# A change to a kernel

A Trainium2 kernel in Tile for eight cores. Each change is traced through the code before it is run; then its result is given, and at the end why.

## The inputs

From the reference program:

~~~python
kernel_name = 'mk_sandwich_d1_jaxref_r4_0dc602'
_drawn_inputs = setup_float32
def setup_float32(seed: int=0):
    np.random.seed(seed)
    _w = jnp.asarray
    def _L0_attn_setup():
        import jax, jax.numpy as jnp
        import numpy as np
        D_MODEL = 256
        NUM_HEADS = 16
        D_K = D_MODEL // NUM_HEADS
        B, S = (4, 512)
        key = jax.random.key(0)
        k1, k2, k3 = jax.random.split(key, 3)
        x = jax.random.normal(k1, (B, S, D_MODEL), dtype=jnp.float32)
        w_qkv = jax.random.normal(k2, (3, NUM_HEADS, D_K, D_MODEL), dtype=jnp.float32) / np.sqrt(D_MODEL)
        w_o = jax.random.normal(k3, (D_MODEL, D_MODEL), dtype=jnp.float32) / np.sqrt(D_MODEL)
        return {'x': x, 'w_qkv': w_qkv, 'w_o': w_o}
    _L0_attn_in = _L0_attn_setup()
    def _L0_ffn_setup():
        import jax, jax.numpy as jnp
        import numpy as np
        D_MODEL, D_FF, RANK = (256, 1024, 64)
        B, S = (4, 1024)
        key = jax.random.key(0)
        ks = jax.random.split(key, 7)
        return {'x': jax.random.normal(ks[0], (B, S, D_MODEL), dtype=jnp.float32), 'U1': jax.random.normal(ks[1], (D_MODEL, RANK), dtype=jnp.float32) * 0.02, 'V1': jax.random.normal(ks[2], (RANK, D_FF), dtype=jnp.float32) * 0.02, 'b1': jnp.zeros((D_FF,), dtype=jnp.float32), 'U2': jax.random.normal(ks[3], (D_FF, RANK), dtype=jnp.float32) * 0.02, 'V2': jax.random.normal(ks[4], (RANK, D_MODEL), dtype=jnp.float32) * 0.02, 'b2': jnp.zeros((D_MODEL,), dtype=jnp.float32)}
    _L0_ffn_in = _L0_ffn_setup()
    _d = {'L0_attn_x': _L0_attn_in['x'], 'L0_attn_w_qkv': _L0_attn_in['w_qkv'], 'L0_attn_w_o': _L0_attn_in['w_o'], 'L0_ffn_U1': _L0_ffn_in['U1'], 'L0_ffn_V1': _L0_ffn_in['V1'], 'L0_ffn_b1': _L0_ffn_in['b1'], 'L0_ffn_U2': _L0_ffn_in['U2'], 'L0_ffn_V2': _L0_ffn_in['V2'], 'L0_ffn_b2': _L0_ffn_in['b2']}
    _x0 = _d['L0_attn_x']
    _d['L0_attn_x'] = jax.random.normal(jax.random.fold_in(jax.random.key(0), 1), (8, 1024, 256), dtype=_x0.dtype)
    del _x0
    return _d
def setup_float32(seed=0):
    import zlib
    import numpy as np
    out = dict(_drawn_inputs(seed))
    spreads = {'L0_ffn_b1': (0.0, 0.1), 'L0_ffn_b2': (0.0, 0.1)}
    factors = {'L0_ffn_U1': 3.59, 'L0_ffn_V1': 3.605}
    for name, (base, spread) in spreads.items():
        noise = np.random.default_rng([zlib.crc32(name.encode()), seed]).standard_normal(out[name].shape)
        drawn = base * np.exp(spread * noise) if base else spread * noise
        out[name] = jnp.asarray(drawn.astype(out[name].dtype))
    for name, factor in factors.items():
        out[name] = (out[name] * factor).astype(out[name].dtype)
    return out
def setup_inputs():
    return {k: jnp.asarray(v).astype(jnp.bfloat16) for k, v in setup_float32(0).items()}
~~~

## The kernel

This version passes the check below.

~~~python
from contextlib import ExitStack
from concourse import mybir
from concourse.libnrt import ArmIdentity
from concourse.kernels.custom_comms.operand import get_peer_info
import concourse.bass as bass
from concourse.masks import make_identity
FP = mybir.dt.float32
BF = mybir.dt.bfloat16
AF = mybir.ActivationFunctionType
ALU = mybir.AluOpType
AX = mybir.AxisListType
EPS = 1e-5
SAFE = 4 * 60.0
NCH = 4
ENG = [mybir.EngineType.PE, mybir.EngineType.Activation, mybir.EngineType.DVE, mybir.EngineType.Pool]
CW = 256
def input_shard_spec():
    return {"L0_attn_x": (("core_a", "core_b", "hbm"), None, None)}
def kernel(tc, ins, outs):
    nc = tc.nc
    out = outs[0]
    x_d = ins["L0_attn_x"][0].rearrange("(c t p) m -> c p t m", c=NCH, p=128)
    wqkv_d = ins["L0_attn_w_qkv"].rearrange("q h k m -> (q h k) m").rearrange("(r p) m -> p r m", p=128)
    with tc.sbuf_pool(name="const", bufs=1) as cp, \
         tc.sbuf_pool(name="work", bufs=2) as wp, \
         tc.sbuf_pool(name="ptp", bufs=8) as ptp, tc.sbuf_pool(name="gsp", bufs=3) as gp_, \
         tc.psum_pool(name="psp", bufs=1) as psp:
        def bank(b, n=1, dt=FP):
            t = psp.tile([128, 512 * n], FP, name=f"bank{b}_{n}", offset=2048 * b)
            return t[:] if dt == FP else t[:].bitcast(dt)
        pair_n = [0]
        def pair():
            pair_n[0] += 1
            return 2 * ((pair_n[0] - 1) % 3)
        def ms(dt=FP):
            return bank(7, 1, dt)
        xs = [cp.tile([128, 2, 256], BF, name=f"x{c}") for c in range(NCH)]
        wq_sb = cp.tile([128, 6, 256], BF, name="wq_sb")
        wo_sb = cp.tile([128, 2, 256], BF, name="wo_sb")
        u1 = cp.tile([128, 2, 64], BF, name="u1")
        v1 = cp.tile([128, 1024], BF, name="v1")
        u2 = cp.tile([128, 8, 64], BF, name="u2")
        v2 = cp.tile([128, 256], BF, name="v2")
        v2c = cp.tile([128, 1, 256], BF, name="v2c")
        nc.sync.dma_start(out=xs[0][:], in_=x_d[0])
        nc.gpsimd.memset(v1[64:128, :], 0.0)
        nc.gpsimd.memset(v2[64:128, :], 0.0)
        nc.scalar.dma_start(out=wq_sb[:], in_=wqkv_d)
        for c in range(1, NCH):
            nc.sync.dma_start(out=xs[c][:], in_=x_d[c])
        nc.sync.dma_start(out=wo_sb[:], in_=ins["L0_attn_w_o"].rearrange("(r p) d -> p r d", p=128))
        nc.sync.dma_start(out=u1[:], in_=ins["L0_ffn_U1"].rearrange("(c p) r -> p c r", p=128))
        nc.sync.dma_start(out=v1[0:64, :], in_=ins["L0_ffn_V1"][:, :])
        nc.sync.dma_start(out=v1[64:65, :], in_=ins["L0_ffn_b1"][:].unsqueeze(0))
        nc.sync.dma_start(out=u2[:], in_=ins["L0_ffn_U2"].rearrange("(c p) r -> p c r", p=128))
        nc.sync.dma_start(out=v2[0:64, :], in_=ins["L0_ffn_V2"][:, :])
        nc.sync.dma_start(out=v2[64:65, :], in_=ins["L0_ffn_b2"][:].unsqueeze(0))
        warm = cp.tile([128, 512], BF, name="warm")
        ident = cp.tile([128, 128], BF, name="ident")
        nhalf = cp.tile([128, 2], FP, name="nhalf")
        par = cp.tile([128, 2], FP, name="par")
        ind = cp.tile([128, 8], FP, name="ind")
        big = cp.tile([128, NCH, 2, 2], FP, name="big")
        flag = cp.tile([1, 1], mybir.dt.int32, name="flag")
        wT = cp.tile([128, 3, 2, 256], BF, name="wT")
        woT = cp.tile([128, 2, 256], BF, name="woT")
        va = cp.tile([128, 8, 16, 17], BF, name="va")
        xT = [cp.tile([128, 2, CW], BF, name=f"xT{c}") for c in range(NCH)]
        qs = [cp.tile([128, 2, CW], BF, name=f"qs{c}") for c in range(NCH)]
        qp2 = [cp.tile([128, 2, 8, CW], BF, name=f"qp{c}") for c in range(2)]
        qp = [qp2[c % 2] for c in range(NCH)]
        kT = [cp.tile([128, 2, CW], BF, name=f"kT{c}") for c in range(NCH)]
        x1 = [cp.tile([128, 2, 256], FP, name=f"x1_{c}") for c in range(NCH)]
        res = [cp.tile([128, 256], BF, name=f"res{i}") for i in range(8)]
        pT1 = [cp.tile([128, CW], BF, name=f"pT1_{c}") for c in range(5)]
        low = cp.tile([128, 128], FP, name="low")
        lowT = cp.tile([128, 128], FP, name="lowT")
        identf = cp.tile([128, 128], FP, name="identf")
        ones8 = cp.tile([8, 128], FP, name="ones8")
        qf = [cp.tile([128, 128], BF, name=f"qf{i}") for i in range(8)]
        every = [cp.tile([128, 8, 256], BF, name=f"ev{i}") for i in range(8)]
        def stats(src, tag, split=False):
            k = len(src)
            st = wp.tile([128, 2, 6], FP, name="st" + tag)
            mv = wp.tile([128, 2, 2], FP, name="mv" + tag)
            rs = wp.tile([128, 2], FP, name="rs" + tag)
            for t in range(k):
                nc.vector.bn_stats(st[:, t, :], src[t])
            def rest():
                for t in range(k):
                    nc.vector.bn_aggr(mv[:, t, :], st[:, t, :])
                ve = wp.tile([128, 2], FP, name="ve" + tag)
                nc.vector.tensor_scalar(ve[:, 0:k], mv[:, 0:k, 1], EPS, None, op0=ALU.add)
                nc.gpsimd.tensor_tensor(rs[:, 0:k], ve[:, 0:k], nhalf[:, 0:k], op=ALU.pow)
                return mv, rs
            return rest if split else rest()
        def ln_T(src, dst, tag, split=False):
            k = len(src)
            if split:
                rest = stats(src, tag, True)
                yield -1
                mv, rs = rest()
            else:
                mv, rs = stats(src, tag)
            yield -2
            xn = wp.tile([128, 2, 256], BF, name="xn" + tag)
            for t in range(k):
                nc.vector.tensor_scalar(xn[:, t, :], src[t], mv[:, t, 0:1], rs[:, t:t + 1],
                                        op0=ALU.subtract, op1=ALU.mult)
            yield 1
            to_T([xn[:, t, :] for t in range(k)], dst)
            yield 2
        def to_T(src, dst):
            k = len(src)
            ps = ms(BF)[:, 0:256 * k].rearrange("p (a q) -> p a q", a=2)
            for mc in range(2):
                for t in range(k):
                    nc.tensor.transpose(ps[:, mc, t * 128:(t + 1) * 128], src[t][:, mc * 128:(mc + 1) * 128], ident[:])
            nc.vector.tensor_copy(dst, ps)
        def wtrans(i):
            ps = bank(pair(), 1, BF)
            for r in range(2):
                for mc in range(2):
                    nc.tensor.transpose(ps[:, mc * 256 + r * 128:mc * 256 + r * 128 + 128],
                                        wq_sb[:, 2 * i + r, mc * 128:(mc + 1) * 128], ident[:])
            dst = wT[:, i, :, :].rearrange("p c d -> p (c d)")
            return lambda: nc.scalar.copy(dst, ps[:, 0:512])
        def pad_op(eng, c, s_, b, T):
            eng.tensor_scalar(qp[c][32 * s_:32 * s_ + 32, T, 2 * s_ + b, :], qs[c][32 * s_:32 * s_ + 32, T, :],
                              par[32 * s_:32 * s_ + 32, b:b + 1], None, op0=ALU.mult)
        def qk_mm(c, qk, T, dst):
            for mc in range(2):
                nc.tensor.matmul(dst, lhsT=wT[:, qk, mc, T * 128:(T + 1) * 128], rhs=xT[c][:, mc, :], start=(mc == 0), stop=(mc == 1))
        def prep0():
            src = [xs[0][:, t, :] for t in range(2)]
            mv, rs = stats(src, "z")
            yield
            xn = wp.tile([128, 2, 256], BF, name="xnz")
            for t in range(2):
                nc.vector.tensor_scalar(xn[:, t, :], src[t], mv[:, t, 0:1], rs[:, t:t + 1], op0=ALU.subtract, op1=ALU.mult)
            yield
            to_T([xn[:, t, :] for t in range(2)], xT[0][:])
            yield
            pb, pk = pair(), pair()
            q0, q1 = bank(pb)[:, 0:256], bank(pb + 1)[:, 0:256]
            k0, k1 = bank(pk)[:, 0:256], bank(pk + 1)[:, 0:256]
            qk_mm(0, 0, 0, q0)
            qk_mm(0, 1, 0, k0)
            qk_mm(0, 0, 1, q1)
            qk_mm(0, 1, 1, k1)
            nc.vector.tensor_copy(qs[0][:, 0, :], q0)
            nc.scalar.copy(kT[0][:, 0, :], k0)
            for j in range(8):
                if j < 6:
                    pad_op(nc.vector, 0, j // 2, j % 2, 0)
                else:
                    nc.scalar.activation(qp[0][96:128, 0, j, :], q0[96:128, :], AF.Copy, scale=par[96:128, j % 2:j % 2 + 1])
            nc.scalar.copy(kT[0][:, 1, :], k1)
            nc.vector.tensor_copy(qs[0][:, 1, :], q1)
            yield
            for j in range(8):
                pad_op(nc.vector, 0, j // 2, j % 2, 1)
                if j == 2:
                    yield
            yield
        def v_gen(c):
            ps = ms().rearrange("p (t d) -> p t d", t=2)
            for t in range(2):
                for mc in range(2):
                    nc.tensor.matmul(ps[:, t, :], lhsT=xT[c][:, mc, t * 128:(t + 1) * 128], rhs=wT[:, 2, mc, :],
                                     start=(mc == 0), stop=(mc == 1))
            nc.vector.tensor_copy(va[:, 2 * c:2 * c + 2, :, 0:16], ps.rearrange("p t (h d) -> p t h d", d=16))
            yield 2
        def prep(c):
            yield from ln_T([xs[c][:, t, :] for t in range(2)], xT[c], "a", c == 1)
            pb = pair()
            ps = [bank(pb + qk).rearrange("p (t q) -> p t q", t=2) for qk in range(2)]
            for T in range(2):
                qk_mm(c, 0, T, ps[0][:, T, :])
            nc.vector.tensor_copy(qs[c][:], ps[0])
            yield 1
            for T in range(2):
                qk_mm(c, 1, T, ps[1][:, T, :])
            nc.vector.tensor_copy(kT[c][:], ps[1])
            yield -1
            largest(c)
            while c >= 2 and now[0] + 2 < last_S[2 * c - 3]:
                yield -1
            if c == 1:
                for s_ in range(4):
                    for b in range(2):
                        pad_op(nc.vector, c, s_, b, slice(0, 2))
            else:
                for h in range(8):
                    nc.sync.dma_start(out=qp[c][16 * h:16 * h + 16, :, h, :], in_=qs[c][16 * h:16 * h + 16, :, :])
            yield 1
            yield from v_gen(c)
        def largest(c):
            for j, t in enumerate((qs[c], kT[c])):
                nc.vector.tensor_reduce(big[:, c, j, :], t[:], op=ALU.max, axis=AX.X, apply_absolute_value=True)
        def guard():
            bm = wp.tile([128, 2, 2], FP, name="bm")
            pr = wp.tile([128, 2], FP, name="pr")
            nc.vector.tensor_reduce(bm[:], big[:].rearrange("p c j t -> p j t c"), op=ALU.max, axis=AX.X)
            nc.vector.tensor_tensor(pr[:], bm[:, 0, :], bm[:, 1, :], op=ALU.mult)
            ps = ms()[0:1, 0:16]
            for T in range(2):
                nc.tensor.matmul(ps[:, 8 * T:8 * T + 8], lhsT=pr[:, T:T + 1], rhs=ind[:], start=True, stop=True)
            tb = wp.tile([1, 1], FP, name="tb")
            nc.vector.tensor_reduce(tb[:], ps, op=ALU.max, axis=AX.X)
            nc.vector.tensor_scalar(flag[:], tb[:], SAFE, None, op0=ALU.is_gt)
            yield 2
        def exact(i):
            c, o = i // 2, 128 * (i % 2)
            if i % 2 == 0:
                for T in range(2):
                    nc.vector.tensor_tensor(qp[c][:, T, :, :], qs[c][:, T, :].unsqueeze(1).to_broadcast([128, 8, CW]),
                                            ind[:].unsqueeze(2).to_broadcast([128, 8, CW]), op=ALU.mult)
            mx = wp.tile([128, 16], FP, name="mx")
            for T in range(2):
                for h in range(8):
                    sc = bank(hp[2], 2)
                    for kb in range(i + 1):
                        nc.tensor.matmul(sc[:, kb * 128:kb * 128 + 128], lhsT=qp[c][:, T, h, o:o + 128],
                                         rhs=kT[kb // 2][:, T, (kb % 2) * 128:(kb % 2) * 128 + 128], start=True, stop=True)
                    nc.vector.tensor_tensor(sc[:, i * 128:i * 128 + 128], sc[:, i * 128:i * 128 + 128], low[:], op=ALU.add)
                    nc.vector.tensor_reduce(mx[:, T * 8 + h:T * 8 + h + 1], sc[:, 0:i * 128 + 128], op=ALU.max, axis=AX.X, negate=True)
            mps = ms()[0:8, 0:256].rearrange("p (t q) -> p t q", t=2)
            for T in range(2):
                nc.tensor.transpose(mps[:, T, :], mx[:, 8 * T:8 * T + 8], identf[:])
            mp = wp.tile([8, 2, 8, 128], FP, name="mp")
            for T in range(2):
                nc.vector.tensor_tensor(mp[:, T, :, :], mps[:, T, :].unsqueeze(1).to_broadcast([8, 8, 128]),
                                        identf[0:8, 0:8].unsqueeze(2).to_broadcast([8, 8, 128]), op=ALU.mult)
            av = bank(6)[:, 0:272].rearrange("p (h d) -> p h d", d=17)
            for T in range(2):
                for kb in range(i + 1):
                    sc = bank(hp[2], 2).rearrange("p (h q) -> p h q", h=8)
                    for b in range(2):
                        nc.tensor.matmul(sc[:, 4 * b:4 * b + 4, :], lhsT=kT[kb // 2][:, T, (kb % 2) * 128:(kb % 2) * 128 + 128],
                                         rhs=qp[c][:, T, 4 * b:4 * b + 4, o:o + 128], start=True, stop=False)
                        nc.tensor.matmul(sc[:, 4 * b:4 * b + 4, :], lhsT=ones8[:], rhs=mp[:, T, 4 * b:4 * b + 4, :], start=False, stop=True)
                    pt = ptp.tile([128, 8, 128], BF, name="pt")
                    if kb == i:
                        nc.vector.tensor_tensor(sc, sc, lowT[:].unsqueeze(1).to_broadcast([128, 8, 128]), op=ALU.add)
                    nc.scalar.activation(pt[:], sc, AF.Exp, scale=0.25)
                    for hh in range(8):
                        nc.tensor.matmul(av[:, T * 8 + hh, :], lhsT=pt[:, hh, :], rhs=va[:, kb, T * 8 + hh, :],
                                         start=(T == 0 and kb == 0 and hh == 0), stop=(T == 1 and kb == i), skip_group_check=True)
            normalise(i, av)
        def fallback():
            nc.gpsimd.memset(low[:], 0.0)
            nc.gpsimd.affine_select(out=lowT[:], in_=low[:], pattern=[[1, 128]], base=0, channel_multiplier=-1,
                                    compare_op=ALU.is_ge, fill=-1e30)
            nc.gpsimd.affine_select(out=low[:], in_=low[:], pattern=[[-1, 128]], base=0, channel_multiplier=1,
                                    compare_op=ALU.is_ge, fill=-1e30)
            nc.gpsimd.memset(ones8[:], 1.0)
            make_identity(nc, identf[:])
            for i in range(8):
                exact(i)
            for p in range(4):
                for _ in post(p):
                    pass
            for i in range(2):
                H(i, fst[i])
        def normalise(i, av):
            p = piece_of[i]
            t = pieces[p].index(i)
            rc = wp.tile([128, 16], FP, name="rc")
            nc.vector.reciprocal(rc[:], av[:, :, 16])
            nc.vector.tensor_tensor(st_at[p][:, t, :].rearrange("p (h d) -> p h d", d=16), av[:, :, 0:16],
                                    rc[:].unsqueeze(2).to_broadcast([128, 16, 16]), op=ALU.mult)
        def wo_prep():
            ps = ms(BF)[:, 0:512].rearrange("p (a b) -> p a b", a=2)
            for r in range(2):
                for dc in range(2):
                    nc.tensor.transpose(ps[:, dc, r * 128:(r + 1) * 128], wo_sb[:, r, dc * 128:(dc + 1) * 128], ident[:])
            centre(woT, ps, 128, 2)
            yield 2
        def centre(dst, src, p, k):
            st = wp.tile([128, 2, 6], FP, name="stw")
            mv = wp.tile([128, 2, 2], FP, name="mvw")
            for j in range(k):
                nc.vector.bn_stats(st[0:p, j, :], src[:, j, :])
            for j in range(k):
                nc.vector.bn_aggr(mv[0:p, j, :], st[0:p, j, :])
            for j in range(k):
                nc.vector.tensor_scalar(dst[:, j, :], src[:, j, :], mv[0:p, j, 0:1], None, op0=ALU.subtract)
        def v2_prep():
            centre(v2c, v2[:].unsqueeze(1), 128, 1)
            yield 1
        units = [(0, 0, 0), (1, 0, 1), (1, 0, 0), (0, 1, 0), (1, 1, 1), (1, 1, 0)]
        for i in range(2, 8):
            units += [(i, 0, i), (i, 1, i)] + [(i, T, kb) for T in range(2) for kb in range(i)]
        N = len(units)
        a_order = [0, 3, 1, 2, 4, 5] + list(range(6, N))
        first_of, last_of, last_S = {}, {}, {}
        for n in a_order:
            first_of.setdefault(units[n][0], n)
            last_of[units[n][0]] = n
            last_S[units[n][0]] = max(n, last_S.get(units[n][0], 0))
        pieces = [(0, 1), (2, 3), (4, 5), (6,), (7,)]
        piece_of = {i: k for k, p in enumerate(pieces) for i in p}
        st_sc, st_pt, st_av, st_at = {}, {}, {}, {}
        def S(n):
            i, T, kb = units[n]
            sc = bank(pair(), 2).rearrange("p (h q) -> p h q", h=8)
            st_sc[n] = sc
            kk = kT[kb // 2][:, T, (kb % 2) * 128:(kb % 2) * 128 + 128]
            for b in range(2):
                nc.tensor.matmul(sc[:, 4 * b:4 * b + 4, :], lhsT=kk, rhs=qp[i // 2][:, T, 4 * b:4 * b + 4, (i % 2) * 128:(i % 2) * 128 + 128],
                                 start=True, stop=True)
        def E(n):
            i, T, kb = units[n]
            sc = st_sc.pop(n)
            pt = ptp.tile([128, 8, 128], BF, name="pt")
            st_pt[n] = pt
            nc.scalar.activation(pt[:], sc, AF.Exp, scale=0.25)
            if kb == i:
                nc.gpsimd.affine_select(out=pt[:], in_=pt[:], pattern=[[0, 8], [1, 128]],
                                        base=0, channel_multiplier=-1, compare_op=ALU.is_ge, fill=0.0)
        def A(n):
            i, T, kb = units[n]
            pt = st_pt.pop(n)
            first, last = n == first_of[i], n == last_of[i]
            if first:
                st_av[i] = bank(6)[:, 0:272].rearrange("p (h d) -> p h d", d=17)
            av = st_av[i]
            for hh in range(8):
                nc.tensor.matmul(av[:, T * 8 + hh, :], lhsT=pt[:, hh, :], rhs=va[:, kb, T * 8 + hh, :],
                                 start=(first and hh == 0), stop=last, skip_group_check=True)
            if last:
                p = piece_of[i]
                t = pieces[p].index(i)
                if t == 0:
                    st_at[p] = cp.tile([128, 2, 256], BF, name=f"at{p}")
                normalise(i, av)
                if t == len(pieces[p]) - 1:
                    add(post(p), 0 if p == 4 else 2)
        def tok(tile_list, p):
            return [tile_list[i // 2][:, i % 2, :] for i in pieces[p]]
        def post(p):
            k = len(pieces[p])
            W = 128 * k
            at = st_at[p]
            nc.gpsimd.memset(pT1[p][64:128, 0:W], 1.0)
            for i in pieces[p]:
                nc.gpsimd.memset(qf[i][64:128, :], 1.0)
            aT = wp.tile([128, 2, CW], BF, name="aT")
            to_T([at[:, t, :] for t in range(k)], aT[:, :, 0:W])
            yield 2
            ps = ms().rearrange("p (t m) -> p t m", t=2)
            for t in range(k):
                for dc in range(2):
                    nc.tensor.matmul(ps[:, t, :], lhsT=aT[:, dc, t * 128:(t + 1) * 128], rhs=woT[:, dc, :],
                                     start=(dc == 0), stop=(dc == 1))
            mv, rs = stats([ps[:, t, :] for t in range(k)], "b")
            yield ("hold", -2)
            xr, x1r = tok(xs, p), tok(x1, p)
            for t in range(k):
                nc.vector.scalar_tensor_tensor(x1r[t], ps[:, t, :], rs[:, t:t + 1], xr[t], op0=ALU.mult, op1=ALU.add)
            yield -1
            hT = wp.tile([128, 2, CW], BF, name="hT")
            yield from ln_T(x1r, hT[:, :, 0:W], "c")
            pp = ms()[0:64, 0:W]
            for mc in range(2):
                nc.tensor.matmul(pp, lhsT=u1[:, mc, :], rhs=hT[:, mc, 0:W], start=(mc == 0), stop=(mc == 1))
            nc.vector.tensor_copy(pT1[p][0:64, 0:W], pp)
            yield 1
        gst, fst = {}, {}
        def H(i, ph=None):
            ph = bank(pairH(i), 2) if ph is None else ph
            p = piece_of[i]
            o = 128 * pieces[p].index(i)
            for f in range(8):
                nc.tensor.matmul(ph[:, f * 128:(f + 1) * 128], lhsT=v1[:, f * 128:(f + 1) * 128], rhs=pT1[p][:, o:o + 128], start=True, stop=True)
            fst[i] = ph
        def G(i):
            gst[i] = gp_.tile([128, 8, 128], BF, name="gs")
            nc.scalar.activation(gst[i][:], fst[i].rearrange("p (f q) -> p f q", f=8), AF.Gelu_apprx_tanh)
        def Q(i):
            pq = bank(6)[0:64, 0:128]
            for f in range(8):
                nc.tensor.matmul(pq, lhsT=u2[:, f, :], rhs=gst[i][:, f, :], start=(f == 0), stop=(f == 7))
            nc.vector.tensor_copy(qf[i][0:64, :], pq)
        def F(i):
            ps = bank(hp[2] + i % 2)[:, 0:256]
            nc.tensor.matmul(ps, lhsT=qf[i][:], rhs=v2c[:, 0, :], start=True, stop=True)
            fst[i] = ps, stats([ps], f"d{i % 2}")[1]
        def O(i):
            ps, rs = fst[i]
            nc.vector.scalar_tensor_tensor(res[i][:], ps, rs[:, 0:1], x1[i // 2][:, i % 2, :], op0=ALU.mult, op1=ALU.add)
            send(i)
        def pairH(i):
            return hp[i % 2]
        bg = []
        now = [0]
        held = []
        def add(gen, d=0, front=False, pe=True):
            e = [now[0] + d, gen, pe]
            bg.insert(0, e) if front else bg.append(e)
            return e
        def advance(e):
            try:
                r = next(e[1])
            except StopIteration:
                if e in bg:
                    bg.remove(e)
                return False
            if isinstance(r, tuple):
                held.append(e)
                r = r[1]
            e[0] = now[0] + abs(r)
            e[2] = r > 0
            return True
        def step(force=False, pe=True):
            for e in held or list(bg):
                if force or e[0] <= now[0] and (pe or not e[2]):
                    if e in held:
                        held.remove(e)
                    if advance(e):
                        return
        def finish(e):
            while held:
                advance(held.pop())
            while advance(e):
                while held:
                    advance(held.pop())
        with ExitStack() as tail, tc.manual_schedule(engines=set(ENG)):
            nc.vector.memset(warm[:], 0.0)
            make_identity(nc, ident[:])
            nc.gpsimd.memset(nhalf[:], -0.5)
            nc.vector.memset(qp[0][:, 0, :, :], 0.0)
            nc.gpsimd.memset(qp[0][:, 1, :, :], 0.0)
            wps = bank(6)
            def heat(k):
                for _ in range(k):
                    nc.tensor.matmul(wps, lhsT=warm[:, 0:128], rhs=warm[:], start=True, stop=True)
            heat(9)
            nc.vector.tensor_reduce(par[:], ident[:].rearrange("p (s b d) -> p b s d", b=2, d=16), op=ALU.add, axis=AX.XY)
            nc.vector.tensor_reduce(ind[:], ident[:].rearrange("p (h d) -> p h d", d=16), op=ALU.add, axis=AX.X)
            p0 = prep0()
            next(p0)
            wt = [wtrans(i) for i in range(3)]
            wt[0]()
            wt[1]()
            next(p0)
            pe = {1: add(prep(1), 0, False, False)}
            step(True)
            next(p0)
            step(True)
            heat(2)
            next(p0)
            wt[2]()
            step(True)
            S(0)
            nc.gpsimd.memset(qp[1][:, 0, :, :], 0.0)
            next(p0)
            step(True)
            next(p0)
            nc.gpsimd.memset(va[:, :, :, 16:17], 1.0)
            nc.gpsimd.memset(qp[1][:, 1, :, :], 0.0)
            S(1)
            step(True)
            nxt = 0
            ready_av = 0
            for n in range(N):
                now[0] = n
                if n + 2 < N:
                    i2 = units[n + 2][0]
                    if n + 2 >= 6 and n + 2 == first_of[i2] and i2 % 2 == 0:
                        finish(pe[i2 // 2])
                    S(n + 2)
                E(n)
                for _ in range(2):
                    if nxt < N:
                        m = a_order[nxt]
                        i, T, kb = units[m]
                        if n < m + (3 if kb == i else 2) or (m == first_of[i] and n < ready_av):
                            break
                        A(m)
                        nxt += 1
                        if m == last_of[i]:
                            ready_av = n + 2
                if n == 3:
                    pe[2] = add(prep(2), 0, True, False)
                if n == 8:
                    add(wo_prep(), 0, True)
                if n == 4:
                    largest(0)
                if n == 46:
                    gd = add(guard(), 0, True)
                if n == 54:
                    finish(gd)
                    unsafe = nc.values_load(flag[:], engines=ENG, min_val=0, max_val=1)
                if n == 44:
                    add(v2_prep(), 0, False, False)
                if n == 18:
                    pe[3] = add(prep(3), 0, True, False)
                if n == 0:
                    step(True)
                    step(True)
                    add(v_gen(0), 0, True)
                elif n == 1:
                    step(True)
                elif n >= 4:
                    step(pe=n % 2 == 0 or n >= 42)
            cc = tail.enter_context(tc.collective(replica_groups=[list(range(8))], shared_outs=[e[:] for e in every], sems=8))
            od = out.rearrange("r (i p) m -> i p r m", p=128)
            home = {ArmIdentity(k, n=128).logical: ArmIdentity(k, n=128).pa for k in range(128)}
            def send(i):
                for arm in tc.SwitchCoreId([mybir.EngineType.Pool, mybir.EngineType.SP], n=128):
                    rank = arm.logical % 8
                    base = arm.logical - rank
                    if rank != 0:
                        to = get_peer_info(arm.pa, home[base])
                        cc.remote_dma(every[i][:, rank, :], res[i][:], remote_sem=cc.sems[i], pid=to.peer_pid,
                                      routing_id=to.peer_routing_id, dma_engine_mask=to.peer_dma_mask)
                    else:
                        if i == 0:
                            cc.wait_entry_barrier(synchronizes=[])
                        inc = sum(bin(get_peer_info(home[base + r], arm.pa).peer_dma_mask).count("1") for r in range(1, 8))
                        cc.wait_inc(cc.sems[i], inc, acquire=[every[i][:]])
                        nc.sync.dma_start(out=od[i][:, 1:8, :], in_=every[i][:, 1:8, :])
                        nc.sync.dma_start(out=od[i][:, 0, :], in_=res[i][:])
            while bg:
                step(True)
            hp = [pair(), pair(), pair()]
            def heat2(k):
                ps = bank(hp[2])
                for _ in range(k):
                    nc.tensor.matmul(ps, lhsT=warm[:, 0:128], rhs=warm[:], start=True, stop=True)
            H(0)
            while nxt < N - 1:
                A(a_order[nxt])
                nxt += 1
            H(1)
            A(a_order[nxt])
            heat2(4)
            chain = bg.pop()[1]
            with tc.If(unsafe > 0, preferred_fallthrough_block=False):
                fallback()
            next(chain)
            heat2(2)
            for i in range(7):
                G(i)
                if i in (0, 2, 4, 5, 6):
                    next(chain)
                if i < 1:
                    heat2(2)
                Q(i)
                if i < 5:
                    H(i + 2)
                if i >= 1:
                    O(i - 1)
                F(i)
            for _ in chain:
                pass
            H(7)
            G(7)
            O(6)
            Q(7)
            F(7)
            O(7)
~~~

## The check

Each version is built for the chip and then run in the instruction-level simulator with its race detector on. The run must end, and the outputs must be finite and agree with the reference within bounds. A version can fail by a data race, a semaphore race, a deadlock, NaN or inf, wrong values, a read of memory that it has not written, or a refusal by the build. The simulator fills memory that was never written with NaN and refuses most reads of bytes that still belong to an earlier tile. Tile gives a tile its slot at its first write; tiles of one tag take their slots in the order in which the code first writes them, while other ready work may be reordered; a deadlock over slots is found when the kernel is built. The race detector takes semaphore waits and drains, with what follows from them, as order. Queue order serves between TensorE's matmuls and transposes, except in the row-tile case below; on another engine it does not order a compute instruction's write after an earlier compute instruction's read, whatever the distance. It also counts as data races, when nothing orders them, two engines on one PSUM bank and 32-partition quadrant, reads included; two matmuls from different row tiles of one tiling mode into one bank and quadrant; and two Pool instructions in which different Q7 cores both read or both write the same 16 partitions, the cores being counted from each operand's start partition. A wait on an engine's compute instruction covers its earlier compute instructions. Most reads of SBUF or PSUM bytes last written under another tensor's name are refused, padding included.

## Change 1, to the kernel above

~~~diff
--- before.py
+++ after.py
@@ -60,7 +60,8 @@
         nhalf = cp.tile([128, 2], FP, name="nhalf")
         par = cp.tile([128, 2], FP, name="par")
         ind = cp.tile([128, 8], FP, name="ind")
-        big = cp.tile([128, NCH, 2, 2], FP, name="big")
+        indb = cp.tile([128, 8], BF, name="indb")
+        big = cp.tile([8, 2, 2, NCH], FP, name="big")
         flag = cp.tile([1, 1], mybir.dt.int32, name="flag")
         wT = cp.tile([128, 3, 2, 256], BF, name="wT")
         woT = cp.tile([128, 2, 256], BF, name="woT")
@@ -183,7 +184,7 @@
                 qk_mm(c, 1, T, ps[1][:, T, :])
             nc.vector.tensor_copy(kT[c][:], ps[1])
             yield -1
-            largest(c)
+            nm.append(add(norms(c), 0, True, False))
             while c >= 2 and now[0] + 2 < last_S[2 * c - 3]:
                 yield -1
             if c == 1:
@@ -195,20 +196,28 @@
                     nc.sync.dma_start(out=qp[c][16 * h:16 * h + 16, :, h, :], in_=qs[c][16 * h:16 * h + 16, :, :])
             yield 1
             yield from v_gen(c)
-        def largest(c):
+        def norms(c):
+            sq = wp.tile([128, 2, 2, CW], BF, name="sq")
             for j, t in enumerate((qs[c], kT[c])):
-                nc.vector.tensor_reduce(big[:, c, j, :], t[:], op=ALU.max, axis=AX.X, apply_absolute_value=True)
+                nc.gpsimd.tensor_tensor(sq[:, j, :, :], t[:], t[:], op=ALU.mult)
+            yield 4
+            for j in range(2):
+                ps = ms()[0:8, :].rearrange("p (t q) -> p t q", t=2)
+                nc.tensor.matmul(ps, lhsT=indb[:], rhs=sq[:, j, :, :], start=True, stop=True)
+                nc.vector.tensor_reduce(big[:, j, :, c], ps, op=ALU.max, axis=AX.X)
+                yield 1
         def guard():
-            bm = wp.tile([128, 2, 2], FP, name="bm")
-            pr = wp.tile([128, 2], FP, name="pr")
-            nc.vector.tensor_reduce(bm[:], big[:].rearrange("p c j t -> p j t c"), op=ALU.max, axis=AX.X)
+            bm = wp.tile([8, 2, 2], FP, name="bm")
+            pr = wp.tile([8, 2], FP, name="pr")
+            pm = wp.tile([8, 1], FP, name="pm")
+            nc.vector.tensor_reduce(bm[:], big[:], op=ALU.max, axis=AX.X)
             nc.vector.tensor_tensor(pr[:], bm[:, 0, :], bm[:, 1, :], op=ALU.mult)
-            ps = ms()[0:1, 0:16]
-            for T in range(2):
-                nc.tensor.matmul(ps[:, 8 * T:8 * T + 8], lhsT=pr[:, T:T + 1], rhs=ind[:], start=True, stop=True)
-            tb = wp.tile([1, 1], FP, name="tb")
-            nc.vector.tensor_reduce(tb[:], ps, op=ALU.max, axis=AX.X)
-            nc.vector.tensor_scalar(flag[:], tb[:], SAFE, None, op0=ALU.is_gt)
+            nc.vector.tensor_reduce(pm[:], pr[:], op=ALU.max, axis=AX.X)
+            nc.vector.tensor_scalar(pm[:], pm[:], SAFE * SAFE, None, op0=ALU.is_gt)
+            yield 1
+            ps = ms()[0:1, 0:1]
+            nc.tensor.matmul(ps, lhsT=pm[:], rhs=ones8[:, 0:1], start=True, stop=True)
+            nc.vector.tensor_scalar(flag[:], ps, 0.5, None, op0=ALU.is_gt)
             yield 2
         def exact(i):
             c, o = i // 2, 128 * (i % 2)
@@ -254,7 +263,6 @@
                                     compare_op=ALU.is_ge, fill=-1e30)
             nc.gpsimd.affine_select(out=low[:], in_=low[:], pattern=[[-1, 128]], base=0, channel_multiplier=1,
                                     compare_op=ALU.is_ge, fill=-1e30)
-            nc.gpsimd.memset(ones8[:], 1.0)
             make_identity(nc, identf[:])
             for i in range(8):
                 exact(i)
@@ -396,6 +404,7 @@
         bg = []
         now = [0]
         held = []
+        nm = []
         def add(gen, d=0, front=False, pe=True):
             e = [now[0] + d, gen, pe]
             bg.insert(0, e) if front else bg.append(e)
@@ -439,6 +448,8 @@
             heat(9)
             nc.vector.tensor_reduce(par[:], ident[:].rearrange("p (s b d) -> p b s d", b=2, d=16), op=ALU.add, axis=AX.XY)
             nc.vector.tensor_reduce(ind[:], ident[:].rearrange("p (h d) -> p h d", d=16), op=ALU.add, axis=AX.X)
+            nc.vector.tensor_copy(indb[:], ind[:])
+            nc.gpsimd.memset(ones8[:], 1.0)
             p0 = prep0()
             next(p0)
             wt = [wtrans(i) for i in range(3)]
@@ -487,10 +498,12 @@
                 if n == 8:
                     add(wo_prep(), 0, True)
                 if n == 4:
-                    largest(0)
-                if n == 46:
+                    nm.append(add(norms(0), 0, True, False))
+                if n == 58:
+                    for e in nm:
+                        finish(e)
                     gd = add(guard(), 0, True)
-                if n == 54:
+                if n == 62:
                     finish(gd)
                     unsafe = nc.values_load(flag[:], engines=ENG, min_val=0, max_val=1)
                 if n == 44:
~~~

### Trace

1. Hunks, in order.
   - Hunk 1 adds `indb` (128×8, BF), and `big` becomes `[8, 2, 2, NCH]`.
   - Hunk 2, in `prep`: `largest(c)` becomes `nm.append(add(norms(c), 0, True, False))`.
   - Hunk 3: `norms` squares into `sq` (`wp`, two slots) on Pool, then matmuls into bank 7 and reduces into `big`. `guard` is rewritten with `bm`, `pr`, `pm` and `ones8`.
   - Hunk 4 drops the `ones8` memset from `fallback`.
   - Hunk 5 adds the list `nm`.
   - Hunk 6 writes `indb` and `ones8` at the start.
   - Hunk 7: `norms(0)` is queued at n=4, the guard moves to 58 and the load to 62.

2. `indb`, `big` and `ones8`: who writes them first?
   - `nc.vector.tensor_copy(indb[:], ind[:])` follows the reduce that fills `ind`. `nc.gpsimd.memset(ones8[:], 1.0)` stands next to it. Both precede the loop.
   - `ind[p,h]` is 1 where p//16 = h, since the reduce sums `ident` over groups of 16 columns.
   - `big[:, j, :, c]` is written for j=0,1 and for c=1,2,3 (from `prep`) and c=0 (n=4). `bm` reads all sixteen columns, so every column needs its writer issued first. That depends on step 6.

3. Shapes and operand rules in `norms`.
   - The matmul takes lhsT [128,8] and rhs [128,2,256], both BF. The output is [8,2,256] fp32, which is 512 columns or 2 KiB, exactly one bank; the Trainium skill's PSUM page limits one matmul to one bank.
   - Pool touches only SBUF there (`sq`, `qs`, `kT`), so its lack of a PSUM port is respected. The reduce reads one PSUM input and writes fp32 SBUF [8,2].
   - `sq` and `qs` start at partition 0, so core k serves the same 16 partitions in both Pool squares, as in `affine_select` on `pt`. The two squares write different bytes (`sq[:, 0]`, `sq[:, 1]`).

4. Could the two `sq` slots deadlock? 26-placeholder Unit indices: tile 2 starts at 6, tile 3 at 12, tile 4 at 20, tile 5 at 30, tile 6 at 42, tile 7 at 56; N=72.
   - n=0: two steps bring prep(1) past its k copy. n=1 runs `v_gen(0)`. n=3 queues prep(2) at the front.
   - n=4: n+2=6 is `first_of[2]`, so `finish(pe[1])` runs; it queues norms(1) and completes prep(1). Then norms(0) is put in front, and the step squares chunk 0 (slot 0), due 8 with `pe` True.
   - n=5 is odd: norms(1) still has `pe` False, so it squares (slot 1), due 9.
   - n=6: prep(2) stats. n=8: `wo_prep`. n=9: prep(2) `xn`.
   - n=10 and 12: norms(0) matmuls j=0 and j=1. n=14 and 16: norms(1) matmuls. Both slots have their last readers issued.

5. The later chunks.
   - n=18: n+2=20 is `first_of[4]`, so `finish(pe[2])` runs the rest of prep(2) and queues norms(2). The loop `now[0] + 2 < last_S[1]` is 20 < 5, false. The `qp` DMAs and `v_gen(2)` are issued before S(20). prep(3) is queued and takes n=18's step.
   - n=19: norms(2) squares into slot 0, whose matmuls were issued at 10 and 12.
   - prep(3) takes 20, 22, 24 and 26. At n=27 it queues norms(3); 29 < `last_S[3]`=19 is false.
   - n=28: norms(3) squares into slot 1, last read at 16. The write order is chunks 0, 1, 2, 3 and each slot is released in time. Deadlock over `sq` does not occur.
   - prep(2) is later than it might be, but its `finish` still precedes S(20); prep(3)'s `finish` falls at n=40.

6. The guard. Can an entry of `nm` be already exhausted at n=58? `finish(e)` calls `advance`; `next` raises StopIteration, and `if e in bg:` protects the removal, so it returns False harmlessly. Unfinished ones run to the end. All of `big` is therefore written before `add(guard(), 0, True)`. The step at 58 forms `pm`, 59 issues the matmul and `flag`, and 62 finishes it and loads. `finish` empties `held` first, so a held post cannot postpone it past the load.

7. Bank 7 while a post is held: `ps` of `post` stays live across `yield ("hold", -2)`. `step` looks at `held or list(bg)`, so no `norms` matmul is issued meanwhile, and `finish` pops `held` before advancing `norms`. Within `norms`, each `ms()` has its matmul and its reduce in one advance. In `guard`, `yield 1` stands before `ms()`, so no bank 7 tile is live across it.

8. Could moved priorities let three posts crowd the two-slot tags (`aT`, `hT`, `xnc`)? `post(p)` entries sit in order behind the front ones. After a post's `aT` write it is due two later; one other post at most can start in between, and at n+2 the older one is met first in `bg`. The same holds for the `yield 2` after `hT`. `norms` in front delays all of them alike. No third first write overtakes the first tile's last use.

9. The guard matmul: lhsT `pm` [8,1], rhs `ones8[:, 0:1]` [8,1], both fp32, output [1,1]. K=8 may sit in a smaller row tile than the full-array matmuls of bank 7. Every earlier bank 7 user ends with a VectorE read that the new matmul must wait for, and the `flag` read separates the next one. The order is through semaphores. `flag` is int32 in SBUF, from one PSUM input.

10. Value of the flag. It bounds |q·k|² by |q|²|k|² against 240² = 57600. Normalised x with weights over 16 gives unit-variance entries, so |q|² averages 16 over 16 dims; maxima around 65 give roughly 4000. The flag is 0 and `fallback` is skipped, as intended. Even if taken, `ones8` is already 1.0.

11. Space: `sq` adds 2×2048 B; a rough total is 165 KiB per partition, against about 208 KiB usable. `chain = bg.pop()[1]` still sees post(4), because `while bg: step(True)` drains everything, `norms` being long finished.

12. Weighing: no fault was met. The riskiest new access is the third and fourth `sq` write; it is closed by the matmuls of `norms(0)` and `norms(1)` issued by n=16, ahead of n=19 and n=28. The second is `bm`'s read of `big`, closed by `for e in nm: finish(e)`. The forecast is that the version should pass.

Verdict before the run: it passes the check (chance of passing: 88 in 100).

### Result

The version deadlocked.

~~~text
concourse.bass_interp.DeadlockException: Deadlock detected!
Tile sq_853 (needed by I-854, InstTensorTensor from kernel.py::202) is waiting for a slot of tag 'sq' (without tag= or offset=, a tile's tag is its name) of pool 'work' (bufs=2); all of that tag's slots are held by sq_425, sq_698.
If the tiles on a line above must be live at the same time, raise bufs= for their tag or give some of them another tag.
Core 0, ins I-855, InstTensorTensor from kernel.py::202 deadlocked waiting for instruction I-854, InstTensorTensor from kernel.py::202 to start in instruction I-855
Core 0, ins I-874, InstTensorScalarAffineSelect from kernel.py::328 deadlocked waiting for instruction I-855, InstTensorTensor from kernel.py::202 to start in instruction I-874
Core 0, ins I-894, InstTensorScalarAffineSelect from kernel.py::328 deadlocked waiting for instruction I-874, InstTensorScalarAffineSelect from kernel.py::328 to start in instruction I-894
Core 0, ins I-913, InstMatmult from kernel.py::206 deadlocked waiting for instruction I-854, InstTensorTensor from kernel.py::202 to complete in instruction I-913
Core 0, ins I-914, InstTensorReduce from kernel.py::207 deadlocked waiting for instruction I-913, InstMatmult from kernel.py::206 to complete in instruction I-914
Core 0, ins I-916, InstMatmult from kernel.py::319 deadlocked waiting for instruction I-913, InstMatmult from kernel.py::206 to start in instruction I-916
Core 0, ins I-917, InstMatmult from kernel.py::319 deadlocked waiting for instruction I-916, InstMatmult from kernel.py::319 to start in instruction I-917
Core 0, ins I-921, InstMatmult from kernel.py::338 deadlocked waiting for instruction I-874, InstTensorScalarAffineSelect from kernel.py::328 to complete in instruction I-921
Core 0, ins I-921, InstMatmult from kernel.py::338 deadlocked waiting for instruction I-917, InstMatmult from kernel.py::319 to start in instruction I-921
Core 0, ins I-922, InstMatmult from kernel.py::338 de
~~~

## Trying a fix

The message, cut after I-922, says `sq_853`, first written by I-854 (line 202, a Pool square), finds both `sq` slots held. `norms(1)` is queued already at n=0, so prep(2), queued in front at n=3, outranks it. Squares: norms(0) n=4, norms(1) n=6, norms(2) n=19, norms(3) n=28. Even steps at 10 and 12 go to norms(0), 14 and 16 to prep(2), 18 to 26 to prep(3). Norms(0) frees its slot for norms(2), but norms(1) and norms(2) have issued no matmul by n=28; they are likely `sq_425` and `sq_698`. Their readers come after norms(3)'s matmul I-913 (n=32), which itself needs I-854. The change's `sq = wp.tile` line sets it off. Three chunks must be live together: one `cp` tile per chunk supplies this whatever the step order.

~~~diff
--- before.py
+++ after.py
@@ -198,5 +198,5 @@
             yield from v_gen(c)
         def norms(c):
-            sq = wp.tile([128, 2, 2, CW], BF, name="sq")
+            sq = cp.tile([128, 2, 2, CW], BF, name=f"sq{c}")
             for j, t in enumerate((qs[c], kT[c])):
                 nc.gpsimd.tensor_tensor(sq[:, j, :, :], t[:], t[:], op=ALU.mult)
~~~

Each chunk's `sq` is written once into its own slot, so no square waits for a release. Space grows by 4 KiB, from 2 to 4 tiles of 2048 B. The remaining norms matmuls fall at 32 to 42, before `guard` at 58. The main risk is delayed posts: post(0) and post(1) first write `aT` at 43 and 44, read at 45 and 49, and post(2) writes near 61, so its two slots suffice. A hidden fault elsewhere is possible but unlikely. Chance of passing: 88 in 100.

The patched version passed the check.

The pass confirms that separate `sq` tiles end the deadlock; the patched version was not run on a chip. It cures the fault: squares and matmuls keep their places in the queues, no order is added, and only 4 KiB per partition is given up. Which chunks held the two slots is not shown by the run, nor are the trips forecast for `aT`; both rest on recounting `step`.

## Why change 1 failed

`manual_schedule` fixes each listed engine's queue in code order. Tile can give a third tile of a two-slot tag its slot only after an earlier one's last reader, so that reader must not stand behind work that needs the third tile. Before the change `largest(c)` reduced straight into the `const` tile `big` within one advance, with no rotating tile to hold. With a tag per chunk, `finish(e)` still issues whatever readers are left before the guard.

On a chip. The build stops while the instructions are being ordered, so no program exists and nothing reaches a chip.

The trace in hindsight. Step 4 asked the right question but left an advance out of its account of n=0. "n=0: two steps bring prep(1) past its k copy" holds, yet five forced steps stand before the loop, so the first of the two takes the k copy and the second already queues `norms(1)`. The claim that `finish(pe[1])` at n=4 "queues norms(1)" is therefore false, and so is the order that put it ahead of `prep(2)`.

Step 4's n=6 for the stats of `prep(2)` and n=9 for its `xn` are wrong too; they came at 5 and 7. So is its n=5 for the squares of `norms(1)`, "due 9": they came at n=6 and were due at 10. At 14 and 16 stood the transposes and q matmuls of `prep(2)`, where the step wrote "n=14 and 16: norms(1) matmuls". Step 4's "Both slots have their last readers issued", step 5's "slot 1, last read at 16" and "Deadlock over `sq` does not occur", and step 12's weighing fall with it.

Step 5 itself showed `prep(3)` taking 20 to 26, which also starves `norms(2)`. Counting the printed `step(True)` calls showed this before the run.

To carry over. When a generator that writes a rotating tile and reads it in later steps is inserted into a one-advance-per-trip queue, list the queue after every insertion, counting each forced step, and check that before each first write that finds the tag's slots taken, at least one holder has issued its last read.
